# A change to a kernel

A Trainium2 kernel in raw Bass. Each change is traced through the code before it is run; then its result is given, and at the end why.

## The inputs

From the reference program:

~~~python
kernel_name = 'mk_xattn_ffn_d1_seqx_r4_842b16'
~~~

The reference program's inputs, by name, type and shape:

~~~text
x: float32 [8, 512, 256]
ctx_1024: float32 [8, 512, 256]
L0_xattn_wq: float32 [256, 256]
L0_xattn_bq: float32 [256]
L0_xattn_wk: float32 [256, 256]
L0_xattn_bk: float32 [256]
L0_xattn_wv: float32 [256, 256]
L0_xattn_bv: float32 [256]
L0_xattn_wo: float32 [256, 256]
L0_xattn_bo: float32 [256]
L0_ffn_Wg: float32 [256, 8]
L0_ffn_bg: float32 [8]
L0_ffn_W1: float32 [8, 256, 512]
L0_ffn_b1: float32 [8, 512]
L0_ffn_W2: float32 [8, 512, 256]
L0_ffn_b2: float32 [8, 256]
~~~

## The kernel

This version passes the check below. Parts that the changes do not touch are left out, as marked.

~~~python
from contextlib import ExitStack
import concourse.bass as bass
import concourse.mybir as mybir
from concourse.alu_op_type import AluOpType as ALU
ACT = mybir.ActivationFunctionType
AX = mybir.AxisListType
F32 = mybir.dt.float32
F32R = mybir.dt.float32r
BF16 = mybir.dt.bfloat16
I32 = mybir.dt.int32
P = 128
B, S, D = 8, 512, 256
H, DH = 16, 16
NT = S // P
DC = D // P
HPG = 4
NG = H // HPG
G = NG * B
HPF = P // DH
EPS = 1e-5
SCALE = DH ** -0.5
HALF = 64
PARTS = 3
# ... lines 24 to 42 stand in the diff
LAST_ROUTE_POST = {(3, 2): "softmax", (3, 3): "first", (3, 4): "second", (3, 5): "gates"}
SPLIT = {("K", 0): 0, ("Q", 0): 1, ("Q", 1): 2, ("K", 1): 3}
E, TOPK, HID = 8, 2, 512
HC = HID // P
TEMP, GATE_EPS = 5.0, 1e-9
TOKENS = B * S
CAP = TOKENS + P
ROWS = E * CAP + P
GATE0, TOKEN, ROW_W = D, D + E, D + E + 1
# ... lines 52 to 54 left out
AHEAD = 8
# ... lines 56 to 59 left out
class Chain:
    def __init__(self, eng, sem, length, n):
        self.eng, self.sem, self.length, self.base, self.k = eng, sem, length, length * n, 0
    def link(self, instruction):
        self.k += 1
        instruction.then_inc(self.sem, 1)
        self.eng.wait_ge(self.sem, self.base + self.k)
    def end(self):
        assert self.k == self.length, (self.k, self.length)
def units(i, g, p):
# ... lines 70 to 77 stand in the diff
        if 0 <= b < B and (g, p) in table:
            out.append((table[g, p], b))
    return out
# ... lines 81 to 96 left out
def build(nc, x, ctx_kv, wqT, bq, wkT, bk, wvT, bv, woT, bo, wg, bg, w1, b1, w2, b2, out):
    with ExitStack() as stack:
        def sb(name, shape, dt=F32):
            return stack.enter_context(nc.sbuf_tensor(name, shape, dt))
        def sem(name):
            return stack.enter_context(nc.semaphore(name))
# ... lines 103 to 109 left out
        before = sb("before", [P, P], BF16)
# ... lines 111 to 115 left out
        pad = sb("pad", [P, ROW_W])
        xg = sb("xg", [P, NT, ROW_W])
# ... lines 118 to 141 left out
        n_up = sb("n_up", [P, E], I32)
        n_sh = sb("n_sh", [P, E], I32)
        n_tiles = sb("n_tiles", [P, E])
# ... lines 145 to 153 stand in the diff
        rstd = sb("rstd", [P, NT])
        mhalf = sb("mhalf", [P, NT])
        stats2 = sb("stats2", [P, NT, 6])
# ... lines 157 to 159 left out
        with ExitStack() as attention:
            def att(name, shape, dt=F32):
                return attention.enter_context(nc.sbuf_tensor(name, shape, dt))
# ... lines 163 to 170 left out
            bk_sb = att("bk_sb", [P, DC])
            bv_sb = att("bv_sb", [P, D])
            qk32 = att("qk32", [P, 2, S])
            qk_hi = att("qk_hi", [P, 2, S], F32R)
            qk_lo = att("qk_lo", [P, 2, S], F32R)
            q_st = att("q_st", [P, H // 2, S], F32R)
            k_st = att("k_st", [P, H // 2, S], F32R)
            probs = att("probs", [P, NT, HPG, S])
# ... lines 179 to 187 stand in the diff
        w1_hi = sb("w1_hi", [P, E, DC, HID], F32R)
        w2_hi = sb("w2_hi", [P, E, HC, D], F32R)
        b1_sb = sb("b1_sb", [P, E, HID])
        b2_sb = sb("b2_sb", [P, E, D])
# ... lines 192 to 208 left out
        y_raw = sb("y_raw", [P, 2, D])
        y_sb = sb("y_sb", [P, RING, D])
        ring = [stack.enter_context(nc.psum_tensor(f"ring{n}", [P, 2, S], F32)) for n in range(RINGS)]
        ps_pv = stack.enter_context(nc.psum_tensor("ps_pv", [P, S], F32))
        ps_x = stack.enter_context(nc.psum_tensor("ps_x", [P, S], F32))
        ps_h = [ring[0][:, n, :] for n in range(2)]
        ps_ht = [ring[1][:, n, :] for n in range(2)]
        ps_y = [ring[2][:, n, :] for n in range(2)]
# ... lines 217 to 228 stand in the diff
        x_in = [sem(f"x_in{b}") for b in range(B)]
        kv_in, qk_weights_in = sem("kv_in"), sem("qk_weights_in")
        ones_set, ident_set, bq_scaled = sem("ones_set"), sem("ident_set"), sem("bq_scaled")
        ones_in = sem("ones_in")
        max_full, max_free = sem("max_full"), sem("max_free")
        st_full, exp_done = sem("st_full"), sem("exp_done")
        pv_done, o_out = sem("pv_done"), sem("o_out")
        split_done = sem("split_done")
        q_stored, k_stored = sem("q_stored"), sem("k_stored")
        stack_in = [sem(f"stack_in{g}") for g in range(NG)]
# ... lines 239 to 245 stand in the diff
        passed_dve, passed_pool, passed_sp = sem("passed_dve"), sem("passed_pool"), sem("passed_sp")
        ln2_chain, ln2_stats, rstd2_done, xg_done = sem("ln2_chain"), sem("ln2_stats"), sem("rstd2_done"), sem("xg_done")
# ... lines 248 to 266 left out
        def _(sp):
# ... lines 268 to 271 left out
            def load_kv(b):
                if b > 0:
                    sp.wait_ge(full["CT1"], b)
                sp.dma_start(kv[:], kv_tiles[:, b * NT:(b + 1) * NT, :]).then_inc(kv_in, 16)
            def load_stack(b, g):
                if b > 0:
                    sp.wait_ge(st_full, NP * (NG * (b - 1) + g + 1))
                    sp.wait_ge(max_full, NP * (NG * (b - 1) + g + 1))
                for dst, src, stored in ((k_st, k_dram, k_stored), (q_st, q_dram, q_stored)):
                    sp.wait_ge(stored, 16 * PARTS * (2 * b + g // 2 + 1))
                    settle(sp, passed_sp)
                    for h in range(2):
# ... lines 284 to 292 stand in the diff
                sp.wait_ge(split_done, 8 * b + 2 * (SPLIT[kind, f] + 1))
                settle(sp, passed_sp)
                for part, src in enumerate(order):
                    sp.dma_start(dram[bass.ds(b, 1), f, part * DH:(part + 1) * DH].rearrange("o d g r h s -> (o d g r h) s"),
                                 src[:, n, :].bitcast(F32)).then_inc(stored, 16)
# ... lines 298 to 307 stand in the diff
                sp.dma_start(out_tiles[:, b * NT:(b + 1) * NT, :],
                             x_all[:, b * NT:(b + 1) * NT, :]).then_inc(out_done, 16)
            def load_w2(e, last=False):
                sp.wait_ge(out_done, 16 * (e + 1))
                sp.wait_ge(xg_done, NT * (e + 1))
# ... lines 313 to 342 stand in the diff
            load_x(0)
            for w, src, bias, bsrc in ((wk_sb, wkT, bk_sb, bk), (wq_sb, wqT, bq_sb, bq)):
                sp.dma_start(w[:], src.rearrange("(c p) n -> p c n", p=P)).then_inc(qk_weights_in, 16)
                sp.dma_start(bias[:], bsrc.rearrange("(c p) -> p c", p=P), allow_slow_non_contiguous=True).then_inc(qk_weights_in, 16)
            for dst, src in ((wv_sb, wvT), (wo_sb, woT)):
                sp.dma_start(dst[:], src.rearrange("(c p) n -> p c n", p=P)).then_inc(weights_in, 16)
            sp.dma_start(wg_sb[:], wg.rearrange("(c p) e -> p c e", p=P)).then_inc(weights_in, 16)
            for dst, src in ((bg_sb, bg), (bv_sb, bv), (bo_sb, bo)):
                sp.dma_start(dst[:], src.partition_broadcast(P)).then_inc(weights_in, 16)
# ... lines 352 to 358 stand in the diff
            load_stack(0, 0)
            load_stack(0, 1)
            load_kv(1)
            store_parts("Q", 0, 1)
            store_parts("K", 0, 1)
            load_stack(0, 2)
            load_stack(0, 3)
            put_max(0, 0)
            load_x(2)
            sp.wait_ge(pool_const, 11)
# ... lines 369 to 374 stand in the diff
            sp.wait_ge(pv_done, NT * G)
            sp.dma_start(b1_sb[:], b1.rearrange("e h -> (e h)").partition_broadcast(P).rearrange("p (e h) -> p e h", e=E)).then_inc(b12_in, 16)
            sp.dma_start(b2_sb[:], b2.rearrange("e h -> (e h)").partition_broadcast(P).rearrange("p (e h) -> p e h", e=E)).then_inc(b12_in, 16)
            sp.wait_ge(pad_rows_done, 1)
            for e in range(E):
                row = sp.value_load(pad_rows[0:1, e:e + 1], min_val=0, max_val=ROWS - P)
                sp.dma_start(xs_dram[bass.ds(row, P), :], pad[:]).then_inc(padded, 16)
# ... lines 382 to 385 left out
            def load_rows(j):
                if j >= AHEAD:
                    sp.wait_ge(f_added[j % RING], added_by(j - AHEAD))
                row = sp.value_load(row_tab[0:1, j:j + 1], min_val=0, max_val=ROWS - P)
                sp.dma_start(xs[:, j % AHEAD, :], xs_dram[bass.ds(row, P), :]).then_inc(xs_in[j % AHEAD], 16)
            for j in range(TILES):
# ... lines 392 to 398 stand in the diff
            nc.gpsimd.memset(mhalf[:], -0.5).then_inc(pool_chain, 1)
            nc.gpsimd.memset(ident[:], 0.0).then_inc(pool_chain, 1)
            pool.wait_ge(pool_chain, 2)
            nc.gpsimd.affine_select(out=ident[:], in_=ident[:], compare_op=ALU.not_equal, fill=1.0, base=0,
                                    pattern=[[-1, P]], channel_multiplier=1).then_inc(ident_set, 1)
            nc.gpsimd.memset(v_aug[:], 0.0).then_inc(pool_chain, 1)
            pool.wait_ge(pool_chain, 3)
            nc.gpsimd.memset(v_aug[:, :, :, DH:DH + 1], 1.0).then_inc(pool_chain, 1)
            pool.wait_ge(pool_chain, 4)
# ... lines 408 to 420 left out
            nc.gpsimd.tensor_scalar(region[:], region[:], 8.0, None, ALU.mult).then_inc(pool_const, 1)
            nc.gpsimd.memset(pad[:, TOKEN:TOKEN + 1].bitcast(I32), NO_TOKEN).then_inc(pool_const, 1)
            def ln2(b):
                pool.wait_ge(ln2_stats, b + 1)
                nc.gpsimd.tensor_tensor(rstd2[:], veps2[:], mhalf[:], ALU.pow).then_inc(rstd2_done, 1)
                if b > 0:
                    pool.wait_ge(scattered, 16 * TOPK * NT * b)
                    pool.wait_ge(full["XG1"], b)
# ... lines 429 to 431 left out
                nc.gpsimd.tensor_copy(xg[:, :, TOKEN].bitcast(I32), token[:]).then_inc(token_chain, 1)
                if b < B - 1:
                    pool.wait_ge(rstd2_done, b + 1)
                    for t in range(NT):
                        nc.gpsimd.tensor_scalar(xg[:, t, 0:D], x_all[:, b * NT + t, :], mv2[:, t, 0:1], rstd2[:, t:t + 1],
                                                ALU.subtract, ALU.mult).then_inc(xg_done, 1)
                pool.wait_ge(token_chain, 2 * b + 1)
                nc.gpsimd.tensor_scalar(token[:], token[:], float(S), None, ALU.add).then_inc(token_chain, 1)
            def scatter(b):
# ... lines 441 to 443 left out
                for k in range(TOPK):
                    for t in range(NT):
                        pool.indirect_dma_start(out=xs_dram, out_offset=bass.IndirectOffsetOnAxis(ap=rows[:, k, t:t + 1], axis=0),
                                                in_=xg[:, t, :], in_offset=None).then_inc(scattered, 16)
            def ln(b):
                pool.wait_ge(stats_done, b + 1)
                nc.gpsimd.tensor_tensor(rstd[:], veps[:], mhalf[:], ALU.pow).then_inc(rstd_done, 1)
                if b > 0:
                    pool.wait_ge(rstd_done, b + 1)
                    pool.wait_ge(full["XT1"], b)
                    for t in range(NT):
                        nc.gpsimd.tensor_scalar(xn[:, t, :], x_all[:, b * NT + t, :], mv[:, t, 0:1], rstd[:, t:t + 1],
                                                ALU.subtract, ALU.mult).then_inc(xn_done, 1)
            def add_bo(b):
# ... lines 458 to 461 left out
                nc.gpsimd.tensor_tensor(xs, xs, bo_sb[:].unsqueeze(1).to_broadcast([P, NT, D]), ALU.add).then_inc(bo_added, 1)
            def split(kind, b, f):
                n, k = 1 if kind == "K" else 0, 8 * b + 2 * SPLIT[kind, f]
                for part in (("",) if (kind, f) == ("Q", 1) else ("a", "b")):
                    pool.wait_ge(done[f"{kind}{f}{part}"], b + 1)
                pool.wait_ge((q_stored, k_stored)[n], 16 * PARTS * (2 * b + f))
                settle(pool, passed_pool)
                nc.gpsimd.tensor_copy(qk_hi[:, n, :], qk32[:, n, :]).then_inc(split_done, 1)
                pool.wait_ge(split_done, k + 1)
                nc.gpsimd.tensor_tensor(qk_lo[:, n, :], qk32[:, n, :], qk_hi[:, n, :].bitcast(F32),
                                        ALU.subtract).then_inc(split_done, 1)
            def place_v(b, g):
                if b == 0 and g == 0:
                    pool.wait_ge(weights_in, 16 * 6)
                if g == 0:
                    pool.wait_ge(done["V0"], b + 1)
                    pool.wait_ge(done["V1"], b + 1)
                if b > 0:
                    pool.wait_ge(pv_done, NT * (NG * (b - 1) + g) + NT)
                settle(pool, passed_pool)
                heads = slice(HPG * DH * g, HPG * DH * (g + 1))
                nc.gpsimd.tensor_tensor(
                    v_aug[:, :, HPG * g:HPG * (g + 1), 0:DH],
                    v_flat[:, :, heads].rearrange("p t (h d) -> p t h d", d=DH),
                    bv_sb[:, heads].rearrange("p (h d) -> p h d", d=DH).unsqueeze(1).to_broadcast([P, NT, HPG, DH]),
                    ALU.add).then_inc(v_in, 1)
            def body(i):
                if i > 0:
# ... lines 490 to 506 stand in the diff
                    for g in range(3):
                        place_v(i + 1, g)
# ... lines 509 to 512 left out
            for g in range(NG):
# ... lines 514 to 540 left out
        def _(act):
# ... lines 542 to 544 left out
            def misc(name, b):
                kind = name[:2]
                act.wait_ge(full[name], b + 1)
                if kind == "XT" or kind == "CT":
                    if b > 0:
                        act.wait_ge(full["Q1" if kind == "XT" else "V1"], b)
                    dst = (xnT if kind == "XT" else kvT)[:, int(name[2]), :]
                    nc.scalar.copy(dst, ps_x[:]).then_inc(done[name], 1)
                elif name[0] == "V":
                    if b > 0:
                        act.wait_ge(v_in, NG * b)
                    nc.scalar.copy(v_flat[:, 2 * int(name[1]):2 * int(name[1]) + 2, :],
                                   ps_x[:].rearrange("p (t d) -> p t d", d=D)).then_inc(done[name], 1)
                elif name[0] in "QK":
                    f = int(name[1])
                    earlier = 8 * b + 2 * SPLIT[name[0], 0] + 2 if f else 8 * (b - 1) + 2 * SPLIT[name[0], 1] + 2
                    if earlier > 0:
                        act.wait_ge(split_done, earlier)
                    half = {"": slice(0, S), "a": slice(0, S // 2), "b": slice(S // 2, S)}[name[2:]]
                    if name[0] == "Q":
                        nc.scalar.activation(qk32[:, 0, half], ps_x[:, half], ACT.Identity, bias=bq_sb[:, f:f + 1],
                                             scale=SCALE).then_inc(done[name], 1)
                    else:
                        nc.scalar.activation(qk32[:, 1, half], ps_x[:, half], ACT.Identity,
# ... lines 569 to 592 stand in the diff
                    for p in range(NP):
                        kt, jp = divmod(p, 2)
                        act.wait_ge(st_full, NP * u + p + 1)
                        if jp == 0 and u > 0:
                            act.wait_ge(pv_done, NT * (u - 1) + kt + 1)
                        nc.scalar.activation(probs[:, kt, 2 * jp:2 * jp + 2, :], ring[st_op(u, p) % RINGS][:],
                                             ACT.Exp).then_inc(exp_done, 1)
                        if p == 0 and u > 0:
                            take_o(u - 1)
# ... lines 602 to 608 stand in the diff
            for name in ("CT0", "CT1", "K0a", "K0b", "XT0", "XT1", "Q0a", "Q0b", "Q1", "K1a", "K1b", "V0", "V1"):
                misc(name, 0)
            misc("MT", 0)
# ... lines 612 to 619 stand in the diff
            act.wait_ge(pv_done, NT * G)
            act.wait_ge(w2_in, 16 * (E - 1))
            for e in range(E // 2):
                high_w2(e)
            for name in ("XG0", "XG1"):
                misc(name, B - 1)
# ... lines 626 to 630 left out
            def high_xt(j):
# ... lines 632 to 634 left out
                nc.scalar.copy(xsT_hi[:, j % 2], ps_xt[j % 2][:, 0:DC * P].rearrange("p (c t) -> p c t", t=P)).then_inc(f_xt_hi, 1)
            def high_ht(j):
# ... lines 637 to 639 left out
                nc.scalar.copy(hT_hi[:, j % 2], ps_ht[j % 2].rearrange("p (c t) -> p c t", t=P)).then_inc(f_ht_hi, 1)
# ... lines 641 to 655 left out
        def _(dve):
            def reduce_max(v, p):
                kt, jp = divmod(p, 2)
# ... lines 659 to 665 stand in the diff
                    n = int(part[5])
                    if n == 0:
# ... lines 668 to 670 left out
                    last.then_inc(ln_chain, 1)
                elif part == "sums":
                    dve.wait_ge(ln_chain, 3 * b + 2)
# ... lines 674 to 678 left out
                    last.then_inc(ln_chain, 1)
                    dve.wait_ge(ln_chain, 3 * b + 3)
                    nc.vector.tensor_scalar(veps[:], mv[:, :, 1], EPS, None, ALU.add).then_inc(stats_done, 1)
            def apply_first():
                dve.wait_ge(rstd_done, 1)
# ... lines 684 to 705 stand in the diff
                elif name[:2] == "OP":
                    t = int(name[2])
                    dve.wait_ge(full[name], b + 1)
                    dve.wait_ge(bo_added, b + 1)
                    xs = x_all[:, b * NT + t, :]
                    nc.vector.tensor_tensor(xs, xs, ps_x[:, (t % 2) * D:(t % 2 + 1) * D], ALU.add).then_inc(done[name], 1)
            def ln2(part, b):
                if part[:5] == "stats":
                    n = int(part[5])
                    dve.wait_ge(done["OP1" if n == 0 else "OP3"], b + 1)
                    dve.wait_ge(done["OP0" if n == 0 else "OP2"], b + 1)
# ... lines 717 to 720 left out
                else:
                    dve.wait_ge(ln2_chain, 3 * b + 2)
                    if b > 0:
                        dve.wait_ge(xg_done, NT * b)
# ... lines 725 to 730 left out
            def apply_last(b):
                dve.wait_ge(rstd2_done, b + 1)
                dve.wait_ge(scattered, 16 * TOPK * NT * b)
                dve.wait_ge(full["XG1"], b)
                for t in range(NT):
                    nc.vector.tensor_scalar(xg[:, t, 0:D], x_all[:, b * NT + t, :], mv2[:, t, 0:1], rstd2[:, t:t + 1],
                                            ALU.subtract, ALU.mult).then_inc(xg_done, 1)
# ... lines 738 to 741 left out
            def route_logits(b):
                if not (isinstance(b, int) and b == 0):
                    dve.wait_ge(exp_out, b)
                dve.wait_ge(full["LG"], b + 1)
                nc.vector.tensor_tensor(lg[:], ps_x[:, 0:NT * E].rearrange("p (t e) -> p t e", e=E), over_tiles(bg_sb[:]),
                                        ALU.add).then_inc(done["LG"], 1)
                dve.wait_ge(done["LG"], b + 1)
# ... lines 749 to 793 left out
            def route_rows(b):
# ... lines 795 to 797 left out
                v.tensor_tensor(row_of[:], ps_x[:, 0:NT * E].rearrange("p (t e) -> p t e", e=E), over_tiles(region[:]),
                                ALU.add).then_inc(done["PX"], 1)
                dve.wait_ge(done["PX"], b + 1)
# ... lines 801 to 809 left out
            def split_first(kind, f):
                n, k = 1 if kind == "K" else 0, 2 * SPLIT[kind, f]
                for part in (("",) if (kind, f) == ("Q", 1) else ("a", "b")):
                    dve.wait_ge(done[f"{kind}{f}{part}"], 1)
# ... lines 814 to 819 left out
            def high_w1(e):
                dve.wait_ge(w1_in, 16 * E)
                dve.wait_ge(v_in, NG * B)
# ... lines 823 to 829 left out
            def body(i):
                last = i == B - 1
                for g in range(NG):
                    u = NG * i + g
                    for p in range(NP):
                        if last and g >= 2:
                            e, low = divmod(NP * (g - 2) + p, 2)
                            if low:
                                low_w1(e)
                            else:
# ... lines 840 to 847 stand in the diff
                        if i > 0 and (g, p) in (LAST_LN2 if last else LN2):
                            ln2((LAST_LN2 if last else LN2)[g, p], i - 1)
# ... lines 850 to 853 left out
            for part in ("stats0", "stats1", "sums"):
                ln(part, 0)
            apply_first()
            for part in ("stats0", "stats1", "sums"):
                ln(part, 1)
            for kind, f in SPLIT:
                split_first(kind, f)
            for v in range(2):
                for p in range(NP):
# ... lines 863 to 869 stand in the diff
            apply_last(B - 1)
            def low_w2(e):
# ... lines 872 to 881 left out
            dve.wait_ge(full["CN"], 1)
# ... lines 883 to 908 left out
            v.tensor_scalar(need[:], need_sh[:], 1.0, 16.0, ALU.max, ALU.mult).then_inc(need_done, 1)
# ... lines 910 to 928 left out
            def take_y(j, e):
# ... lines 930 to 937 left out
                v.tensor_scalar(y_sb[:, j % RING, :], y_raw[:, j % 2, :],
                                xs[:, j % AHEAD, bass.ds(e + GATE0, 1)], None, ALU.mult).then_inc(f_scaled, 1)
# ... lines 940 to 954 left out
        def _(pe):
            last = [None]
            def claim(name, value):
                if last[0] is not None:
                    pe.wait_ge(done[last[0][0]], last[0][1])
                last[0] = (name, value)
            def slot(n):
                held = occupant(n)
                if held is not None:
                    kind, u, p = held
                    pe.wait_ge(exp_done if kind == "ST" else max_free, NP * u + p + 1)
                return ring[n % RINGS]
            def score(v, p):
# ... lines 968 to 974 stand in the diff
                    mm = nc.tensor.matmul(ps[:, h, :], q_st[lo:lo + HALF, 2 * g + jp, kt * P:(kt + 1) * P],
                                          k_st[lo:lo + HALF, 2 * g + jp, :], start=True, stop=True)
                mm.then_inc(max_full, 1)
            def score_t(u, p):
# ... lines 979 to 985 stand in the diff
                    mm = nc.tensor.matmul(ps[:, h, :], k_st[lo:lo + HALF, 2 * g + jp, kt * P:(kt + 1) * P],
                                          q_st[lo:lo + HALF, 2 * g + jp, :], start=True, stop=True)
                mm.then_inc(st_full, 1)
            def pv(u, kt):
                b, g = divmod(u, NG)
                pe.wait_ge(exp_done, NP * u + 2 * (kt + 1))
                if kt == 0:
                    if u > 0:
                        pe.wait_ge(o_out, u)
                    pe.wait_ge(v_in, NG * b + g + 1)
                for j in range(HPG):
                    mm = nc.tensor.matmul(ps_pv[2 * DH * j:2 * DH * (j + 1), :], v_aug[:, kt, HPG * g + j, :],
                                          probs[:, kt, j, :], start=(kt == 0), stop=(kt == NT - 1))
                mm.then_inc(pv_done, 1)
            def misc(name, b):
# ... lines 1001 to 1017 stand in the diff
                    for t in range(NT):
                        mm = nc.tensor.transpose(ps_x[:, t * P:(t + 1) * P], src[:, t, c * P:(c + 1) * P], ident[:])
                    mm.then_inc(full[name], 1)
                elif name[0] in "QK":
                    f = int(name[1])
                    w, act_t, t_name = (wq_sb, xnT, "XT") if name[0] == "Q" else (wk_sb, kvT, "CT")
                    half = {"": slice(0, S), "a": slice(0, S // 2), "b": slice(S // 2, S)}[name[2:]]
                    claim(name, b + 1)
                    pe.wait_ge(done[t_name + "0"], b + 1)
                    pe.wait_ge(done[t_name + "1"], b + 1)
                    for c in range(DC):
                        mm = nc.tensor.matmul(ps_x[:, half], w[:, c, f * P:(f + 1) * P], act_t[:, c, half],
                                              start=(c == 0), stop=(c == DC - 1))
                    mm.then_inc(full[name], 1)
                elif name[0] == "V":
                    n = int(name[1])
                    claim(name, b + 1)
                    pe.wait_ge(done["CT1"], b + 1)
                    for h in range(2):
                        for c in range(DC):
                            t = 2 * n + h
                            mm = nc.tensor.matmul(ps_x[:, h * D:(h + 1) * D], kvT[:, c, t * P:(t + 1) * P],
                                                  wv_sb[:, c, :], start=(c == 0), stop=(c == DC - 1))
                    mm.then_inc(full[name], 1)
# ... lines 1042 to 1051 stand in the diff
                    claim(name, b + 1)
                    pe.wait_ge(done["XG0"], b + 1)
                    pe.wait_ge(done["XG1"], b + 1)
                    for t in range(NT):
                        for c in range(DC):
                            mm = nc.tensor.matmul(ps_x[:, t * E:(t + 1) * E], xgT[:, c, t * P:(t + 1) * P], wg_sb[:, c, :],
                                                  start=(c == 0), stop=(c == DC - 1))
                    mm.then_inc(full[name], 1)
                elif name == "PX":
                    claim(name, b + 1)
                    pe.wait_ge(chosen_done, b + 1)
                    for t in range(NT):
                        terms = [(before, chosen[:, t, :])] + [(ones_bf, chosen[:, r, :]) for r in range(t)] + [(ones_bf, seen[:])]
                        for n, (w, src) in enumerate(terms):
                            mm = nc.tensor.matmul(ps_x[:, t * E:(t + 1) * E], w[:], src, start=(n == 0), stop=(n == len(terms) - 1))
                    mm.then_inc(full[name], 1)
                elif name == "CN":
                    claim(name, 1)
                    pe.wait_ge(rows_done, B)
                    nc.tensor.matmul(ps_x[:, 0:E], ones_bf[:], seen[:], start=True, stop=True).then_inc(full[name], 1)
# ... lines 1072 to 1085 left out
            for name in ("CT0", "CT1", "K0a", "K0b", "XT0", "XT1", "Q0a", "Q0b", "Q1", "K1a", "K1b", "V0", "V1"):
# ... lines 1087 to 1090 left out
                misc(name, 0)
            for p in range(NP):
                score(0, p)
            misc("MT", 0)
            for p in range(NP):
                score(1, p)
            pe.wait_ge(ones_in, 32)
# ... lines 1098 to 1105 stand in the diff
                return pe.value_load(e_tab[0:1, bass.ds(j, 1)], min_val=0, max_val=E - 1)
            def turn_x(j):
                pe.wait_ge(xs_in[j % AHEAD], 16 * (j // AHEAD + 1))
                if j >= 2:
                    pe.wait_ge(f_xt_out, j - 1)
                for c in range(DC):
                    mm = nc.tensor.transpose(ps_xt[j % 2][:, c * P:(c + 1) * P], xs[:, j % AHEAD, c * P:(c + 1) * P], ident[:])
                mm.then_inc(f_xt, 1)
            def hidden(j, e):
# ... lines 1115 to 1118 left out
                for n, (x, w, c) in enumerate(terms):
                    mm = nc.tensor.matmul(ps_h[j % 2], x[:, j % 2, c, :], w[:, bass.ds(e, 1), c, :].rearrange("p o h -> p (o h)"),
                                          start=(n == 0), stop=(n == len(terms) - 1))
                mm.then_inc(f_h, 1)
            def turn_h(j):
# ... lines 1124 to 1126 left out
                for c in range(HC):
                    mm = nc.tensor.transpose(ps_ht[j % 2][:, c * P:(c + 1) * P], h_act[:, j % 2, c * P:(c + 1) * P], ident[:])
                mm.then_inc(f_ht, 1)
            def output(j, e):
# ... lines 1131 to 1134 left out
                for n, (h, w, c) in enumerate(terms):
                    mm = nc.tensor.matmul(ps_y[j % 2][:, 0:D], h[:, j % 2, c, :], w[:, bass.ds(e, 1), c, :].rearrange("p o d -> p (o d)"),
                                          start=(n == 0), stop=(n == len(terms) - 1))
                mm.then_inc(f_y, 1)
# ... lines 1139 to 1155 left out
def kernel(**inputs):
# ... lines 1157 to 1161 left out
    for name in INPUTS:
# ... lines 1163 to 1170 left out
        args.append(nc.dram_tensor(f"in_{name}", a.shape, mybir.dt.from_np(a.dtype), kind="ExternalInput").ap())
# ... lines 1172 to 1175 left out
~~~

## The check

Each version is built for the chip and then run in the instruction-level simulator with its race detector on. The run must end, and the outputs must be finite and agree with the reference within bounds. A version can fail by a data race, a semaphore race, a deadlock, NaN or inf, wrong values, a read of memory that it has not written, or a refusal by the build. The simulator fills memory that was never written with NaN and refuses most reads of bytes that still belong to an earlier tile.

## Change 1, to the kernel above

~~~diff
--- before.py
+++ after.py
@@ -24,19 +24,19 @@
 ROW_M = 3 * DH
 NP = NT * HPG // 2
 RINGS = 3
-PREP = {(0, 1): "K0a", (0, 3): "K0b", (0, 5): "Q0a", (0, 7): "Q0b", (2, 1): "Q1", (2, 3): "K1a", (2, 5): "K1b",
-        (2, 7): "V0", (3, 1): "V1"}
+PREP = {(0, 1): "K0a", (0, 2): "K0b", (0, 3): "Q0a", (0, 5): "Q0b", (1, 1): "Q1", (1, 3): "K1a", (1, 4): "K1b",
+        (2, 2): "V0", (2, 3): "V1"}
 NEXT = {(2, 4): "XT0", (2, 6): "XT1", (3, 4): "CT0", (3, 6): "CT1"}
 FIRST = {(0, 1): "CT0", (0, 2): "CT1", (0, 3): "K0a", (0, 4): "XT0", (0, 5): "K0b", (0, 6): "XT1", (0, 7): "Q0a", (1, 1): "Q0b",
-         (2, 1): "Q1", (2, 3): "K1a", (2, 5): "K1b", (2, 7): "V0", (3, 1): "V1"}
-POST = {(0, 4): "AT0", (0, 6): "AT1", (1, 3): "OP0", (1, 4): "OP1", (1, 5): "OP2", (1, 7): "OP3",
+         (1, 3): "Q1", (1, 5): "K1a", (1, 6): "K1b", (2, 2): "V0", (2, 3): "V1"}
+POST = {(1, 5): "OP0", (1, 6): "OP1", (1, 7): "OP2", (2, 1): "OP3",
         (3, 3): "XG0", (3, 5): "XG1", (3, 7): "LG"}
-LATE = {(1, 1): "PX"}
-LAST_POST = {(0, 4): "AT0", (0, 6): "AT1", (1, 1): "OP0", (1, 3): "OP1", (1, 4): "OP2", (1, 5): "OP3",
+LATE = {(1, 2): "PX"}
+LAST_POST = {(1, 1): "OP0", (1, 3): "OP1", (1, 4): "OP2", (1, 5): "OP3",
              (2, 5): "XG0", (2, 7): "XG1", (3, 1): "LG", (3, 6): "PX"}
 LAST_LATE = {(0, 7): "PX"}
 LN = {(0, 3): "stats0", (0, 5): "stats1", (0, 6): "sums"}
-LN2 = {(1, 5): "stats0", (2, 0): "stats1", (2, 1): "sums"}
+LN2 = {(2, 0): "stats0", (2, 2): "stats1", (2, 3): "sums"}
 LAST_LN2 = {(1, 4): "stats0", (1, 6): "stats1", (1, 7): "sums"}
 ROUTE = {(0, 1): "softmax", (0, 2): "first", (0, 4): "second", (0, 7): "gates"}
 LAST_ROUTE = {(0, 1): "softmax", (0, 2): "first", (0, 3): "second", (0, 4): "gates"}
@@ -70,8 +70,6 @@
     u, out = NG * i + g, []
     if p == 0 and u + 1 < G:
         out.append(("MT", u + 1))
-    if p == 2 and u > 0:
-        out.append(("OT", u - 1))
     last = i == B - 1
     for table, b in (((LAST_LATE if last else LATE), i - 2), ((LAST_POST if last else POST), i - 1),
                      ((FIRST if i == 0 else PREP), i + 1), (NEXT, i + 2)):
@@ -145,9 +143,7 @@
         ones_e = sb("ones_e", [P, E])
         ends = sb("ends", [P, E])
         ident = sb("ident", [P, P])
-        ones_row = sb("ones_row", [1, S])
-        negm = sb("negm", [P, 2, HPG, NT])
-        rden = sb("rden", [P, NT * HPG])
+        negm = sb("negm", [P, 2, 2, HPG // 2, NT])
         stats = sb("stats", [P, NT, 6])
         mv = sb("mv", [P, NT, 2])
         veps = sb("veps", [P, NT])
@@ -179,9 +175,10 @@
             v_flat = att("v_flat", [P, NT, D])
             v_aug = att("v_aug", [P, NT, H, 2 * DH])
             mT = att("mT", [HPG * NT, 2, P], F32R)
-            oT = att("oT", [P, S])
-            attn = att("attn", [P, NT, D])
-            attnT = att("attnT", [P, DC, S])
+            oT = att("oT", [P, 2, S])
+            numT = att("numT", [P, DC, S])
+            recT = att("recT", [P, DC, S])
+            den = att("den", [P, DC, 2 * DH])
             xgT = att("xgT", [P, DC, S])
             wo_sb = att("wo_sb", [P, DC, D])
             bo_sb = att("bo_sb", [P, D])
@@ -217,12 +214,14 @@
         ps_xt = [ps_pv, ps_x]
         q_dram = nc.dram_tensor("q_dram", (B, 2, PARTS * DH, 2, 2, 2, S), F32).ap()
         k_dram = nc.dram_tensor("k_dram", (B, 2, PARTS * DH, 2, 2, 2, S), F32).ap()
+        o_dram = nc.dram_tensor("o_dram", (2 * NG, P, S), F32).ap()
+        r_dram = nc.dram_tensor("r_dram", (DC, 2 * HPG, S), F32).ap()
         xs_dram = nc.dram_tensor("xs_dram", (ROWS, ROW_W), F32).ap()
         x_tiles = x.rearrange("(n p) d -> p n d", p=P)
         kv_tiles = ctx_kv.rearrange("(n p) d -> p n d", p=P)
         out_tiles = out.rearrange("(n p) d -> p n d", p=P)
-        names = ["XT0", "XT1", "CT0", "CT1", "K0a", "K0b", "Q0a", "Q0b", "Q1", "K1a", "K1b", "V0", "V1", "MT", "OT",
-                 "AT0", "AT1", "OP0", "OP1", "OP2", "OP3", "XG0", "XG1", "LG", "PX", "CN"]
+        names = ["XT0", "XT1", "CT0", "CT1", "K0a", "K0b", "Q0a", "Q0b", "Q1", "K1a", "K1b", "V0", "V1", "MT",
+                 "OP0", "OP1", "OP2", "OP3", "XG0", "XG1", "LG", "PX", "CN"]
         full = {n: sem(f"full_{n}") for n in names}
         done = {n: sem(f"done_{n}") for n in names}
         weights_in = sem("weights_in")
@@ -239,7 +238,12 @@
         m_in = [sem(f"m_in{g}") for g in range(NG)]
         v_in = sem("v_in")
         stats_done, rstd_done, xn_done = sem("stats_done"), sem("rstd_done"), sem("xn_done")
-        ln_chain, ot_chain, pool_chain = sem("ln_chain"), sem("ot_chain"), sem("pool_chain")
+        ln_chain, pool_chain = sem("ln_chain"), sem("pool_chain")
+        o_stored = [sem(f"o_stored{n}") for n in range(2)]
+        o_in = [sem(f"o_in{c}") for c in range(DC)]
+        den_in = [sem(f"den_in{n}") for n in range(2)]
+        recip_stored = [sem(f"recip_stored{c}") for c in range(DC)]
+        recip_done, attn_done = sem("recip_done"), sem("attn_done")
         bo_added = sem("bo_added")
         out_done = sem("out_done")
         pool_const = sem("pool_const")
@@ -284,9 +288,9 @@
                         sp.dma_start(dst[HALF * h:HALF * h + ROW_M, 2 * g:2 * g + 2, :].bitcast(F32),
                                      src[bass.ds(b, 1), g // 2, :, g % 2, :, h, :].rearrange("o d r s -> (o d) r s")
                                      ).then_inc(stack_in[g], 16)
-                        if dst is q_st and b > 0:
-                            sp.dma_start(q_st[HALF * h + ROW_M:HALF * h + ROW_M + 1, 2 * g:2 * g + 2, :].bitcast(F32).rearrange("o r (c d) -> o (r c) d", d=D),
-                                         pad[0:1, 0:D].unsqueeze(1).to_broadcast([1, 2 * S // D, D])).then_inc(stack_in[g], 16)
+                if b > 0:
+                    sp.dma_start(q_st[ROW_M::HALF, 2 * g:2 * g + 2, :].bitcast(F32).rearrange("o r (c d) -> o (r c) d", d=D),
+                                 pad[0:2, 0:D].unsqueeze(1).to_broadcast([2, 2 * S // D, D])).then_inc(stack_in[g], 16)
             def store_parts(kind, b, f):
                 n, dram, order, stored = ((1, k_dram, (qk_hi, qk_lo, qk_hi), k_stored) if kind == "K" else
                                           (0, q_dram, (qk_hi, qk_hi, qk_lo), q_stored))
@@ -298,10 +302,29 @@
             def put_max(b, g):
                 v = NG * b + g
                 sp.wait_ge(done["MT"], v + 1)
-                for j in range(HPG):
-                    row = HALF * (j % 2) + ROW_M
-                    sp.dma_start(q_st[row:row + 1, 2 * g + j // 2, :].bitcast(F32).rearrange("o (t q) -> o t q", q=P),
-                                 mT[NT * j:NT * (j + 1), v % 2, :].bitcast(F32)).then_inc(m_in[g], 16)
+                sp.dma_start(q_st[ROW_M::HALF, 2 * g:2 * g + 2, :].bitcast(F32),
+                             mT[:, v % 2, :].bitcast(F32)).then_inc(m_in[g], 16)
+            def put_o(u):
+                b, g = divmod(u, NG)
+                sp.wait_ge(o_out, u + 1)
+                sp.dma_start(o_dram[u % (2 * NG)], oT[:, u % 2, :]).then_inc(o_stored[u % 2], 16)
+                if b > 0:
+                    sp.wait_ge(recip_stored[g // 2], 16 * b)
+                lo = HALF * (g % 2)
+                sp.dma_start(den[lo:lo + HALF, g // 2, :], oT[DH::2 * DH, u % 2, :]).then_inc(den_in[g % 2], 16)
+            def put_recip(b, c):
+                sp.wait_ge(recip_done, DC * b + c + 1)
+                sp.dma_start(r_dram[c].rearrange("h (a s) -> (h a) s", a=DH), den[:, c, :]).then_inc(recip_stored[c], 16)
+            def fetch_o(b, c):
+                u = NG * b + 2 * c + 1
+                for w in (u - 1, u):
+                    sp.wait_ge(o_stored[w % 2], 16 * (w // 2 + 1))
+                if b > 0:
+                    sp.wait_ge(full["OP3"], b)
+                two = o_dram[(u - 1) % (2 * NG):(u - 1) % (2 * NG) + 2].rearrange("g (j n d) s -> n (g j) d s", n=2, d=DH)
+                sp.dma_start(numT[:, c, :], two[0]).then_inc(o_in[c], 16)
+                sp.wait_ge(recip_stored[c], 16 * (b + 1))
+                sp.dma_start(recT[:, c, :], r_dram[c].unsqueeze(1).to_broadcast([2 * HPG, DH, S])).then_inc(o_in[c], 16)
             def store_out(b):
                 for t in range(NT):
                     sp.wait_ge(done[f"OP{t}"], b + 1)
@@ -313,30 +336,42 @@
                 sp.dma_start(x_all[:, e * NT:(e + 1) * NT, :],
                              w2[bass.ds(e, 1)].rearrange("o (c p) d -> p (o c) d", p=P)).then_inc(w2_last if last else w2_in, 16)
             def body(i):
+                more = i + 1 < B
                 if i + 2 < B:
                     load_kv(i + 2)
                 if i + 3 < B:
                     load_x(i + 3)
+                put_max(i, 1)
                 if i > 0:
+                    put_o(NG * i - 1)
                     load_stack(i, 3)
-                put_max(i, 1)
-                if i + 1 < B:
+                    put_recip(i - 1, 1)
+                if more:
                     store_parts("K", i + 1, 0)
+                if i > 0:
+                    fetch_o(i - 1, 1)
+                if more:
                     store_parts("Q", i + 1, 0)
                 put_max(i, 2)
-                if i + 1 < B:
+                if more:
                     load_stack(i + 1, 0)
+                put_o(NG * i)
+                if more:
+                    store_parts("Q", i + 1, 1)
+                    store_parts("K", i + 1, 1)
                 load_w1(i)
-                if i + 1 < B:
+                put_max(i, 3)
+                if more:
                     load_stack(i + 1, 1)
-                put_max(i, 3)
+                put_o(NG * i + 1)
                 if i > 0:
                     store_out(i - 1)
-                if i + 1 < B:
-                    store_parts("Q", i + 1, 1)
-                    store_parts("K", i + 1, 1)
+                put_recip(i, 0)
+                fetch_o(i, 0)
+                if more:
+                    put_max(i + 1, 0)
                     load_stack(i + 1, 2)
-                    put_max(i + 1, 0)
+                put_o(NG * i + 2)
                 if i > 0:
                     load_w2(i - 1)
             load_kv(0)
@@ -352,7 +387,7 @@
             sp.wait_ge(ones_set, 4)
             for h in range(2):
                 row = HALF * h + ROW_M
-                sp.dma_start(k_st[row:row + 1, :, :].bitcast(F32), ones_row[:].unsqueeze(1).to_broadcast([1, H // 2, S])).then_inc(ones_in, 16)
+                sp.dma_start(k_st[row:row + 1, :, :].bitcast(F32), oT[0:1, 0, :].unsqueeze(1).to_broadcast([1, H // 2, S])).then_inc(ones_in, 16)
             load_x(1)
             store_parts("K", 0, 0)
             store_parts("Q", 0, 0)
@@ -369,6 +404,9 @@
             sp.dma_start(xs_dram[E * CAP:, :], pad[:]).then_inc(dummy_in, 16)
             for i in range(B):
                 body(i)
+            put_o(G - 1)
+            put_recip(B - 1, 1)
+            fetch_o(B - 1, 1)
             store_out(B - 1)
             load_w2(B - 1, last=True)
             sp.wait_ge(st_full, NP * G)
@@ -392,7 +430,7 @@
                 load_rows(j)
         @block.gpsimd
         def _(pool):
-            nc.gpsimd.memset(ones_row[:], 1.0).then_inc(ones_set, 1)
+            nc.gpsimd.memset(oT[0:1, 0, :], 1.0).then_inc(ones_set, 1)
             nc.gpsimd.memset(pad[:], 0.0).then_inc(ones_set, 1)
             for st in (q_st, k_st):
                 nc.gpsimd.memset(st[:].bitcast(F32), 0.0).then_inc(ones_set, 1)
@@ -490,17 +528,16 @@
                     place_v(i, 3)
                 if i + 1 < B:
                     split("K", i + 1, 0)
+                    split("Q", i + 1, 0)
                 if i + 2 < B:
                     ln(i + 2)
                 if i + 1 < B:
-                    split("Q", i + 1, 0)
+                    split("Q", i + 1, 1)
+                    split("K", i + 1, 1)
                 if i > 1:
                     scatter(i - 2)
                 if i > 0:
                     ln2(i - 1)
-                if i + 1 < B:
-                    split("Q", i + 1, 1)
-                    split("K", i + 1, 1)
                 if i + 2 < B:
                     add_bo(i + 2)
                 if i + 1 < B:
@@ -569,24 +606,22 @@
                                              bias=bk_sb[:, f:f + 1]).then_inc(done[name], 1)
                 elif kind == "MT":
                     if b >= 2:
-                        act.wait_ge(m_in[(b - 2) % NG], 64 * ((b - 2) // NG + 1))
+                        act.wait_ge(m_in[(b - 2) % NG], 16 * ((b - 2) // NG + 1))
                     nc.scalar.copy(mT[:, b % 2, :], ps_x[0:HPG * NT, 0:P]).then_inc(done["MT"], 1)
                 elif kind == "XG":
                     if b > 0:
                         act.wait_ge(full["LG"], b)
                     nc.scalar.copy(xgT[:, int(name[2]), :], ps_x[:]).then_inc(done[name], 1)
-                elif kind == "AT":
-                    if b > 0:
-                        act.wait_ge(full["OP3"], b)
-                    nc.scalar.copy(attnT[:, int(name[2]), :], ps_x[:]).then_inc(done[name], 1)
             def route_exp(b):
                 act.wait_ge(exp_in, b + 1)
                 nc.scalar.activation(ex[:], ld[:], ACT.Exp, scale=1.0 / TEMP).then_inc(exp_out, 1)
             def take_o(u):
                 act.wait_ge(pv_done, NT * (u + 1))
-                if u > 0:
-                    act.wait_ge(full["OT"], u)
-                nc.scalar.copy(oT[:], ps_pv[:]).then_inc(o_out, 1)
+                if u == 0:
+                    act.wait_ge(ones_in, 32)
+                if u >= 2:
+                    act.wait_ge(o_stored[u % 2], 16 * (u // 2))
+                nc.scalar.copy(oT[:, u % 2, :], ps_pv[:]).then_inc(o_out, 1)
             def body(i):
                 for g in range(NG):
                     u = NG * i + g
@@ -602,7 +637,7 @@
                         if (g, p) == (0, 0) and i > 1:
                             route_exp(i - 2)
                         for name, b in units(i, g, p):
-                            if name not in ("OT", "PX", "LG") and name[:2] != "OP":
+                            if name not in ("PX", "LG") and name[:2] != "OP":
                                 misc(name, b)
                         if (g, p) == (3, 1) and i == B - 1:
                             route_exp(i - 1)
@@ -612,8 +647,6 @@
             for i in range(B):
                 body(i)
             take_o(G - 1)
-            for name in ("AT0", "AT1"):
-                misc(name, B - 1)
             def high_w2(e):
                 nc.scalar.copy(w2_hi[:, e], x_all[:, e * NT:(e + 1) * NT, :]).then_inc(w_hi_done, 1)
             act.wait_ge(st_full, NP * G)
@@ -659,7 +692,7 @@
                 dve.wait_ge(max_full, NP * v + p + 1)
                 if p == 0 and v >= 2:
                     dve.wait_ge(full["MT"], v - 1)
-                nc.vector.tensor_reduce(negm[:, v % 2, 2 * jp:2 * jp + 2, kt],
+                nc.vector.tensor_reduce(negm[:, v % 2, :, jp, kt],
                                         ring[mx_op(v, p) % RINGS][:], AX.X, ALU.max, negate=True).then_inc(max_free, 1)
             def ln(part, b):
                 if part[:5] == "stats":
@@ -684,22 +717,15 @@
                 for t in range(NT):
                     nc.vector.tensor_scalar(xn[:, t, :], x_all[:, t, :], mv[:, t, 0:1], rstd[:, t:t + 1],
                                             ALU.subtract, ALU.mult).then_inc(xn_done, 1)
+            def reciprocals(b, c):
+                for n in range(2):
+                    dve.wait_ge(den_in[n], 16 * (DC * b + c + 1))
+                nc.vector.reciprocal(den[:, c, :], den[:, c, :]).then_inc(recip_done, 1)
+            def normalise(b, c):
+                dve.wait_ge(o_in[c], 32 * (b + 1))
+                nc.vector.tensor_tensor(numT[:, c, :], numT[:, c, :], recT[:, c, :], ALU.mult).then_inc(attn_done, 1)
             def misc(name, b):
-                if name == "OT":
-                    bb, g = divmod(b, NG)
-                    dve.wait_ge(full["OT"], b + 1)
-                    if g == 0 and bb > 0:
-                        dve.wait_ge(full["AT1"], bb)
-                    o = ps_x[:].rearrange("p (t h e) -> p t h e", t=NT, h=HPG)
-                    c = Chain(dve, ot_chain, 1, b)
-                    c.link(nc.vector.reciprocal(rden[:].rearrange("p (t h) -> p t h", h=HPG), o[:, :, :, DH]))
-                    c.end()
-                    nc.vector.tensor_tensor(
-                        attn[:, :, HPG * DH * g:HPG * DH * (g + 1)].rearrange("p t (h d) -> p t h d", d=DH),
-                        o[:, :, :, 0:DH],
-                        rden[:].rearrange("p (t h) -> p t h", h=HPG).unsqueeze(3).to_broadcast([P, NT, HPG, DH]),
-                        ALU.mult).then_inc(done["OT"], 1)
-                elif name == "LG":
+                if name == "LG":
                     route_logits(b)
                 elif name == "PX":
                     route_rows(b)
@@ -840,8 +866,16 @@
                                 high_w1(e)
                         if u + 2 < G:
                             reduce_max(u + 2, p)
+                        if i > 0 and (g, p) == (0, 4):
+                            reciprocals(i - 1, 1)
+                        if i > 0 and (g, p) == (1, 1):
+                            normalise(i - 1, 1)
+                        if (g, p) == (2, 4):
+                            reciprocals(i, 0)
+                        if (g, p) == (3, 6):
+                            normalise(i, 0)
                         for name, b in units(i, g, p):
-                            if name in ("OT", "PX", "LG") or name[:2] == "OP":
+                            if name in ("PX", "LG") or name[:2] == "OP":
                                 misc(name, b)
                         if i + 2 < B and (g, p) in LN:
                             ln(LN[g, p], i + 2)
@@ -863,7 +897,9 @@
                     reduce_max(v, p)
             for i in range(B):
                 body(i)
-            for name, b in (("OT", G - 1), ("OP0", B - 1), ("OP1", B - 1), ("OP2", B - 1), ("OP3", B - 1)):
+            reciprocals(B - 1, 1)
+            normalise(B - 1, 1)
+            for name, b in (("OP0", B - 1), ("OP1", B - 1), ("OP2", B - 1), ("OP3", B - 1)):
                 misc(name, b)
             for part in ("stats0", "stats1", "sums"):
                 ln2(part, B - 1)
@@ -968,7 +1004,7 @@
                 b, g = divmod(v, NG)
                 kt, jp = divmod(p, 2)
                 if p == 0:
-                    pe.wait_ge(stack_in[g], 16 * (6 * b + 4))
+                    pe.wait_ge(stack_in[g], 16 * (5 * b + 4))
                 ps = slot(mx_op(v, p))
                 for h in range(2):
                     lo = HALF * h
@@ -979,7 +1015,7 @@
                 b, g = divmod(u, NG)
                 kt, jp = divmod(p, 2)
                 if p == 0:
-                    pe.wait_ge(m_in[g], 64 * (b + 1))
+                    pe.wait_ge(m_in[g], 16 * (b + 1))
                 ps = slot(st_op(u, p))
                 for h in range(2):
                     lo = HALF * h
@@ -1001,17 +1037,11 @@
                 if name == "MT":
                     claim("MT", b + 1)
                     pe.wait_ge(max_free, NP * (b + 1))
-                    nc.tensor.transpose(ps_x[0:HPG * NT, 0:P], negm[:, b % 2, :, :].rearrange("p h t -> p (h t)"),
+                    nc.tensor.transpose(ps_x[0:HPG * NT, 0:P], negm[:, b % 2].rearrange("p h j t -> p (h j t)"),
                                         ident[:]).then_inc(full["MT"], 1)
-                elif name == "OT":
-                    claim("OT", b + 1)
-                    pe.wait_ge(o_out, b + 1)
-                    for qt in range(NT):
-                        mm = nc.tensor.transpose(ps_x[:, qt * P:(qt + 1) * P], oT[:, qt * P:(qt + 1) * P], ident[:])
-                    mm.then_inc(full["OT"], 1)
-                elif name[:2] in ("XT", "CT", "AT", "XG"):
+                elif name[:2] in ("XT", "CT", "XG"):
                     src, ready = {"XT": (xn, (xn_done, NT * (b + 1))), "CT": (kv, (kv_in, 16 * (b + 1))),
-                                  "AT": (attn, (done["OT"], NG * (b + 1))), "XG": (xg, (xg_done, NT * (b + 1)))}[name[:2]]
+                                  "XG": (xg, (xg_done, NT * (b + 1)))}[name[:2]]
                     c = int(name[2])
                     claim(name, b + 1)
                     pe.wait_ge(*ready)
@@ -1042,10 +1072,9 @@
                 elif name[:2] == "OP":
                     t = int(name[2])
                     claim(name, b + 1)
-                    pe.wait_ge(done["AT0"], b + 1)
-                    pe.wait_ge(done["AT1"], b + 1)
+                    pe.wait_ge(attn_done, DC * (b + 1))
                     for c in range(DC):
-                        mm = nc.tensor.matmul(ps_x[:, (t % 2) * D:(t % 2 + 1) * D], attnT[:, c, t * P:(t + 1) * P],
+                        mm = nc.tensor.matmul(ps_x[:, (t % 2) * D:(t % 2 + 1) * D], numT[:, c, t * P:(t + 1) * P],
                                               wo_sb[:, c, :], start=(c == 0), stop=(c == DC - 1))
                     mm.then_inc(full[name], 1)
                 elif name == "LG":
@@ -1098,8 +1127,7 @@
             for i in range(B):
                 body(i)
             pv(G - 1, NT - 1)
-            misc("OT", G - 1)
-            for name in ("AT0", "AT1", "OP0", "OP1", "OP2", "OP3", "XG0", "XG1", "LG", "PX", "CN"):
+            for name in ("OP0", "OP1", "OP2", "OP3", "XG0", "XG1", "LG", "PX", "CN"):
                 misc(name, B - 1)
             pe.wait_ge(tab_done, 1)
             def expert_of(j):
~~~

### Trace

1. Inventory, in diff order.
- Tables PREP, FIRST, POST, LATE, LAST_POST, LN2: units move; AT goes.
- `units`: OT removed.
- SBUF: `ones_row` and `rden` go, `negm` becomes [P,2,2,2,NT], `oT` gets two slots, `numT`, `recT` and `den` replace `attn` and `attnT`.
- DRAM `o_dram`, `r_dram`; semaphores o_stored, o_in, den_in, recip_stored, recip_done, attn_done.
- SP: one pad-row DMA, one `put_max` DMA, new `put_o`, `put_recip`, `fetch_o`, reordered body and tail; ones come from `oT[0:1, 0, :]`.
- Pool: memset into oT, splits moved earlier.
- ACT: m_in wait 16, AT gone, `take_o` waits changed.
- DVE: negm index, `reciprocals`, `normalise`.
- PE: stack_in 5b+4, m_in 16, OT and AT gone, OP reads numT.

2. Counts. `load_stack` issues four DMAs for b=0 and five after, so the total is 64 at b=0, 144 at b=1 and 624 at b=7. PE waits 16*(5b+4): 64, 144, 624. `put_max` gives one 16 per batch; PE waits 16*(b+1) and ACT 16*((b-2)//NG+1). All match.

3. Max layout. `negm[:, v % 2, :, jp, kt]` transposes to rows (h j t). The destination `q_st[ROW_M::HALF, 2*g:2*g+2, :]` is partitions 48 and 112, two slots, 512 columns: 2048 elements, as in 16x128. Row h*8+j*4+t lands at partition 48+64h, slot j, column 128t. This agrees with `score`, where h picks lo=64h and jp the slot. The pad destination is [2,4,256], equal to its source.

4. Output layout. oT row 32j+d holds the numerator, and row 32j+16 the denominator because v_aug column DH is 1. `oT[DH::2*DH]` is rows 16, 48, 80, 112; 4x512 fills den[64,32]. `r_dram` (h a) restores 8x512. The numerator view n=0 gives (g j) d = 128 rows, which match the rows of wo chunk c. Partition steps are in dim 0, where the Trainium skill's DMA page requires them.

5. Space. Per partition: -2048 (ones_row), -64 (rden), +2048 (oT), -4096 (attn), +4096 (recT), +256 (den), a net of +192 bytes. The growth is small. attnT to numT is equal.

6. First data. Pool memsets oT[0:1,0,:] before ones_set reaches 4, and SP reads it afterwards. Does take_o(0) overwrite it during that read? `act.wait_ge(ones_in, 32)` covers both DMAs. numT and recT are filled under o_in 32*(b+1) before `normalise`; den is filled under den_in on both halves before `reciprocals`.

7. Progress. In body(i) SP issues put_o(4i-1) before waiting for recip_done(2i), which DVE gives at (0,4). fetch_o(i-1,1) needs OP3 of i-2, run earlier at (2,1), and precedes normalise at (1,1). put_o(4i+1) precedes put_recip(i,0), given at (2,4). DVE at (2,4) needs scores from load_stack(i+1,0), issued earlier. K1b is at (1,4), before put_max(i,3) for unit 3. The tail orders put_o(31), put_recip, fetch_o before DVE's matching units. No cycle shows in the printed lines; the lines of load_w1 are left out.

8. Reuse of DRAM and destinations. o_dram slot 0 is rewritten at u=8 in body(2); fetch_o(1,0) in body(1) had waited full["OP3"]>=1, hence attn_done 2, hence o_in for batch 0. Body(7), u=28, is guarded the same way. numT and recT are guarded by full["OP3"]>=b. den writes wait for recip_stored. r_dram[c] is rewritten only after recip_done, which follows the previous normalise in DVE order. den_in[0] from u=4b finishes before u=4b+2 issues, because put_recip(b,0) stands between them. These close.

9. Reuse of oT. put_o(u) starts two reads of the slot: `sp.dma_start(o_dram[...], oT[:, u % 2, :])` with o_stored, and `sp.dma_start(den[...], oT[DH::2 * DH, u % 2, :])` with den_in. ACT waits only `o_stored[u % 2], 16 * (u // 2)` before `nc.scalar.copy(oT[:, u % 2, :], ps_pv[:])`. Does anything else order the den read before the overwrite? The DMA page states that completion is not FIFO per issuing engine, and here the den read is issued after the store being waited for. Only DVE waits on den_in.

10. Middle trip, i=0, take_o(2) at unit (3,0), overwriting u=0. Its exp needs ST(3,0). With alternating ST and MX operations on three rings, that slot was held by MX(4,6), released by max_free from DVE's reduce_max at (2,6). DVE had passed reciprocals(0,0) at (2,4), waiting den_in 16 on both. take_o(3) follows. take_o(4) and take_o(5) are covered likewise by reciprocals(0,1) at (0,4) of body 1. The order exists, indirectly, through max scores.

11. Last trip, i=7. `if u + 2 < G` fails for u=30 and 31, so no reduce_max exists in g=2 or 3. take_o(30) runs after the first exp of u=31 and overwrites slot 0, read by den(28). It waits pv_done 124 and o_stored[0] 16*15=240, which covers stores 0 through 28 but not den(28). ST(31,0) now depends on exp_done of unit 30 and on m_in[3]. put_max(7,3) is issued after den(28) but waits only for MT(31), from reduce_max at (1,7).

12. Other paths to ACT before (3,0). XG0 and XG1 of batch 6 at (2,5) and (2,7) rest on xg_done, from ln2 statistics at (1,7). MT(31)'s claim waits OP3 at (1,5). The first DVE result beyond (2,4) that ACT waits for is exp_in in route_exp(6) at (3,1), after take_o(30). That protects take_o(31), not take_o(30). SP waits `recip_done` 15 only after put_max(7,3). The PE body and ring-numbering lines are left out, but no printed line joins den_in 240 to take_o(30).

13. Pool and table moves. LN2 stats0 at (2,0) follows OP1 at (1,6); stats1 at (2,2) follows OP3 at (2,1). Split order matches SPLIT 0..3. LAST OP0 at (1,1) has normalise(6,1) ahead of it in DVE order. Closed.

14. Weighing. Layout, counts and progress hold. The open item is an SBUF write by ACT to rows 16, 48, 80, 112 of oT slot 0, against the den DMA's read for u=28, with no wait between them in the last batch. Timing would usually keep the values right, so a race report is expected rather than wrong numbers. The forecast is a data race.

Verdict before the run: it fails with a data race (chance of passing: 27 in 100).

### Result

The version failed with a data race.

~~~text
RaceCondition: Single-core race (core 0)
WRITE(oT) without proper synchronization with prior op READ(oT) that updates den_in0 to 240, but this WRITE only waited on den_in0 >= 224. The prior op is SDMA packets on HWDGE queue of SP (qSPDynamicHW) engines 0,1,2,3 (#430 on engine 0).
Prior Instruction I-928 :  SP DMACopy wait:S[recip_stored0]>=112 out=[dt.float32@den_set:[[64, 64], [1, 1], [1, 32]]] in=[dt.float32@oT_set+16384:[[32768, 4], [32, 16], [1, 32]]] queue=qSPDynamicHW mode=Copy oob_is_err=True cce_op=AluOpType.bypass single_packet=False ant_dge_precooked=False  update:S[den_in0]+=16
Current Instruction I-5632 : ACT TensorCopy wait:S[o_stored0]>=240 out=[dt.float32@oT_set:[[1024, 128], [1, 512]]] in=[dt.float32@ps_pv_set:[[512, 128], [1, 512]]]  update:S[o_out]++1
~~~

## Trying a fix

Steps 9, 11 and 12 found it. I-928 is the `den` read for u=28, raising `den_in0` to 240; I-5632 is `take_o(30)`, waiting `o_stored0` 240. Its knowledge of `den_in0` stops at 224, u=26. `take_o` must itself wait for the second reader.

~~~diff
--- before.py
+++ after.py
@@ -622,4 +622,5 @@
                 if u >= 2:
                     act.wait_ge(o_stored[u % 2], 16 * (u // 2))
+                    act.wait_ge(den_in[u % 2], 16 * (u // 2))
                 nc.scalar.copy(oT[:, u % 2, :], ps_pv[:]).then_inc(o_out, 1)
             def body(i):
~~~

For u=30 the new wait is 16*15=240, which includes u=28; u=31 is covered likewise on `den_in[1]`. The next increment follows `o_out` of u, so it cannot race the wait. The awaited DMA belongs to the same `put_o` as the store, and its `recip_stored` wait needs only earlier work, so no cycle is added. The remaining risk is a fault in the tail that this report hid. Chance of passing: 85 in 100.

The patched version passed the check.

The pass bears out the forecast: `den_in[0]` at 240 orders the read of u=28 before the copy of unit 30. The patch cures the fault and keeps the change whole; what it gives up is that copy's possible overlap with the `den` read. "`take_o` must itself wait" is too strong: an ACT wait for `recip_done` 15 just ahead of `take_o(30)` would order unit 30 too. The patched version was not run on a chip.

## Why change 1 failed

The deciding rule is in the Trainium skill's DMA page: the full count on a DMA's own completion semaphore shows that this DMA has finished. The store's count says nothing of a DMA issued after it that reads the same slot. A chip could therefore read a later unit's denominators; not run. In the passing kernel PE transposes read oT, and `act.wait_ge(full["OT"], u)` guarded it.

The trace in hindsight. The forecast was right, and steps 9, 11 and 12 decided it; they hold.

Step 10 and the ST(31,0) dependence in step 11 rest on left-out ring numbering and the left-out PE body. Step 12's exp_in order rests partly on left-out routing lines.

The message settles the doubt in step 12 about left-out lines: no other wait had ordered ACT behind that `den` read. The patched version's pass agrees with the layouts, counts and progress in steps 2 to 8.

To carry over. When a change gives a reused buffer a second reader, check that the next writer is ordered after both readers. Trace the last trips separately, where a bound such as `u + 2 < G` removes work that had ordered them indirectly.
